# A change to a kernel

A Trainium2 kernel in raw Bass. Each change is traced through the code before it is run; then its result is given, and at the end why.

## The inputs

The reference program's inputs, by name, type and shape:

~~~text
L0_attn_inputs: float32 [4, 1024, 128]
L0_attn_nu_log: float32 [128]
L0_attn_theta_log: float32 [128]
L0_attn_B_re: float32 [128, 128]
L0_attn_B_im: float32 [128, 128]
L0_attn_C_re: float32 [128, 128]
L0_attn_C_im: float32 [128, 128]
L0_attn_D: float32 [128]
L0_attn_gamma_log: float32 [128]
L0_ffn_router_w: float32 [8, 128]
L0_ffn_router_b: float32 [8]
L0_ffn_w1: float32 [8, 1024, 128]
L0_ffn_b1: float32 [8, 1024]
L0_ffn_w2: float32 [8, 128, 512]
L0_ffn_b2: float32 [8, 128]
~~~

## The kernel

This version passes the check below. Parts that the changes do not touch are left out, as marked.

~~~python
from contextlib import ExitStack
from itertools import islice
import concourse.bass as bass
from concourse import mybir
FP32 = mybir.dt.float32
FP16 = mybir.dt.float16
I32 = mybir.dt.int32
ACT = mybir.ActivationFunctionType
ALU = mybir.AluOpType
AX = mybir.AxisListType.X
P = 128
BATCH, SEQ = 4, 1024
TOK = BATCH * SEQ
GT = SEQ // P
NE, HID, TOPK = 8, 512, 2
HB = HID // P
SLOT = 256
NTILE = TOPK * TOK // SLOT + NE - 1
REG = TOK + SLOT
ROWW = P + 2
WS = 16.0
OUTSIDE = 1 << 20
BIG = 3.0e38
# ... lines 24 to 27 left out
EPS = 1e-5
BUFS = 4
LAG = 2
# ... lines 31 to 37 stand in the diff
LATE = BATCH - 1
RANKED, LISTED = 5, 10
HALVES = 2 * BATCH
SEGS = HALVES * NE
WHOLE = [max(0, (TOPK * SEQ // 2 * (h + 1) - NE * (SLOT - 1) + SLOT - 1) // SLOT) for h in range(HALVES - 1)]
# ... lines 43 to 48 stand in the diff
NC = SEQ // CHUNK
CQ = GT // CHUNK
TURNS = SEQ.bit_length() - 1
def macaron_block(nc, x, nu_log, theta_log, b_re, b_im, c_re_t, c_im_t, d_vec, gamma_log,
                  router_t, router_b, w1_t, b1_t, w2_t, b2, out):
    ctx = ExitStack()
    with ctx:
        def sb(name, shape, dt=FP32):
            return ctx.enter_context(nc.sbuf_tensor(name, shape, dt))
        def sem(name):
            return ctx.enter_context(nc.semaphore(name))
# ... lines 60 to 62 left out
        yin = sb("yin", [P, 2, TOPK, GT, P])
        xn = sb("xn", [P, 2, GT, P])
        xnt = sb("xnt", [P, 3, SEQ])
        rows = sb("rows", [P, TOPK, BATCH, GT, ROWW])
# ... lines 67 to 71 left out
        ident = sb("ident", [P, P])
        before = sb("before", [P, P], FP16)
        ones16 = sb("ones16", [P, P], FP16)
        w1h = sb("w1h", [P, NE * 2 * HID], FP16)
# ... lines 76 to 82 stand in the diff
                      for i in range(2)]
        gate_flat, act_flat = [arena[:, 2 * part + i * HB * SLOT:2 * part + (i + 1) * HB * SLOT] for i in range(2)]
        gate, act = [b.rearrange("p (j s) -> p j s", j=HB) for b in (gate_flat, act_flat)]
# ... lines 86 to 107 stand in the diff
        wk = sb("wk", [P, TOPK, GT])
        slotf = sb("slotf", [P, GT, NE])
        slot1 = sb("slot1", [P, TOPK, GT])
        at_slot = sb("at_slot", [P, TOPK, GT, NE])
# ... lines 112 to 123 left out
        tile_row = sb("tile_row", [P, 1])
        entry = sb("entry", [P, NTILE])
        entry_i = sb("entry_i", [SEGS, NTILE], I32)
# ... lines 127 to 135 stand in the diff
        toff_i = sb("toff_i", [SEGS, 2, NTILE], I32)
        tex_i = sb("tex_i", [SEGS, 2, NTILE], I32)
# ... lines 138 to 144 stand in the diff
        padrow = sb("padrow", [P, 2, ROWW])
        meta = sb("meta", [P, METAS, 2, 2])
        meta_i = meta[:, :, :, :].bitcast(I32)
        xt_t = sb("xt_t", [P, STEP, 2, SLOT], FP16)
        yout = sb("yout", [P, OUTS, 2, P])
        b_pow = sb("b_pow", [P, 2, CHUNK, P])
        bt_pow = sb("bt_pow", [P, 2, CHUNK, P])
# ... lines 152 to 166 left out
        def yin_of(f, g):
            if g < 2:
                return yin[:, g, :, :, :]
            if f == 0:
# ... lines 171 to 181 stand in the diff
        up_ps, y_ps, t_ps = bank[0:4], bank[4:6], bank[6:8]
        up_ring = up_ps + [t_ps[1], t_ps[0]]
        rows16 = rows[:, :, :, :, 0:P].bitcast(FP16)
        halves_dram = [r.bitcast(FP16) for r in rows_dram]
# ... lines 186 to 198 stand in the diff
        s_chosen = sem("s_chosen")
        s_btab = sem("s_btab")
# ... lines 201 to 208 left out
        s_lg = sem("s_lg")
        s_dif = sem("s_dif")
        s_edif = sem("s_edif")
        s_oh = sem("s_oh")
        s_rank = sem("s_rank")
        s_slot = sem("s_slot")
        s_sent = [sem(f"s_sent{h}") for h in range(HALVES)]
# ... lines 216 to 221 left out
        s_chain = sem("s_chain")
        s_xt = [sem(f"s_xt{i}") for i in range(STEP)]
        s_meta = [sem(f"s_meta{i}") for i in range(STEP)]
        s_up = [sem(f"s_up{j}") for j in range(HB)]
        s_gate = [sem(f"s_gate{j}") for j in range(HB)]
        s_act = [sem(f"s_act{j}") for j in range(HB)]
# ... lines 228 to 231 left out
        s_landed = sem("s_landed")
        s_done = sem("s_done")
# ... lines 234 to 240 stand in the diff
        s_bt = sem("s_bt")
        s_bu = sem("s_bu")
# ... lines 243 to 252 left out
        number = {inst: n for n, inst in enumerate(order)}
# ... lines 254 to 271 left out
        def up_bank(f, t, j):
            return up_ring[up_turn[f, t, j]]
# ... lines 274 to 279 stand in the diff
        def list_row(n):
            return t_ps[1][0:SEGS, SEGS:SEGS + NTILE] if n == 2 else list_ps[0:SEGS, 0:NTILE]
        def bias_of(n):
            lo, hi = list_of[n]
            at = (t_ps[1] if n == 2 else list_ps)[:, P:P + 2 * HB * (hi - lo)]
            return at.rearrange("p (j t) -> p j t", j=2 * HB)
        list_of = [(0, NTILE), (0, KNOWN), (KNOWN, NTILE)]
        def wait(eng, semaphore, value):
            if not (isinstance(value, int) and value <= 0):
                eng.wait_ge(semaphore, value)
        def expert_tiles(f, tile):
            for t in range(NTILE):
                tile(t, lambda u: f * NTILE + t + u, lambda u, each: each * sent_before(f, t + u))
        block = ctx.enter_context(nc.Block())
# ... lines 294 to 302 stand in the diff
                    sp.dma_start(xres[:, g, ts, :], x[g].rearrange("(p t) d -> p t d", p=P)[:, ts, :])\
                        .then_inc(s_xin[g], 16)
# ... lines 305 to 318 stand in the diff
                    row0 = sp.value_load(pad_i[0:1, f, e:e + 1], min_val=0, max_val=NE * REG - SLOT)
                    sp.dma_start(rows_dram[f][bass.ds(row0, SLOT), :].rearrange("(p r) w -> p r w", r=2),
# ... lines 321 to 324 left out
                def load(t, n, dma):
                    if f > 0 and t == KNOWN:
                        sp.wait_ge(s_tab, 3)
                    row0 = sp.value_load(toff_i[0:1, f, t:t + 1], min_val=0, max_val=NE * REG)
                    for h in range(HALVES):
                        if t == FIRST_OF[h]:
                            sp.wait_ge(s_sent[h], 16 * SENDS * (f + 1))
                    if t == FIRST_OF[HALVES - 1]:
                        sp.wait_ge(s_pad, 16 * (NE + 1) * (f + 1))
                    wait(sp, s_up[HB - 1], n(1 - STEP))
                    sp.dma_start_transpose(xt_t[:, t % STEP, :, :], halves_dram[f][bass.ds(row0, SLOT), 0:2 * P])\
                        .then_inc(s_xt[t % STEP], 16)
                    wait(sp, s_ysent[t % OUTS], 32 * sent_before(f, t + OUTS - METAS, OUTS))
# ... lines 338 to 340 left out
                    if f > 0 and t == KNOWN - NE:
                        sp.wait_ge(s_ends, 1)
# ... lines 343 to 348 left out
                if f == 0:
                    sp.wait_ge(s_turn, 1)
                sp.wait_ge(s_done, f + 1)
                for g in range(BATCH):
                    if g < LATE:
                        tiles = sp.value_load(done_i[0:1, f, g:g + 1], min_val=1, max_val=2 * NTILE)
                        sp.wait_ge(s_landed, tiles)
                    else:
                        sp.wait_ge(s_landed, (f + 1) * NTILE)
                    if g == 2:
                        sp.wait_ge(s_down, (f + 1) * NTILE)
# ... lines 360 to 363 left out
            for g in range(BATCH):
                sp.wait_ge(s_x1, BATCH + g + 1)
                sp.dma_start(out[g].rearrange("(p t) d -> p t d", p=P), xres[:, g, :, :]).then_inc(s_out, 16)
            sp.wait_ge(s_out, 16 * BATCH)
        @block.gpsimd
        def _(pool):
            pool.memset(ident[:, :], 0.0).then_inc(s_pool, 1)
            pool.memset(before[:, :], 1.0).then_inc(s_pool, 1)
            pool.iota(rev_i[:, 0:NE], pattern=[[-1, NE]], base=NE, channel_multiplier=0).then_inc(s_pool, 1)
            pool.iota(rev_i[:, NE:2 * NE], pattern=[[REG, NE]], base=0, channel_multiplier=0).then_inc(s_pool, 1)
            pool.iota(rev_i[:, 2 * NE:], pattern=[[1, 1]], base=0, channel_multiplier=1).then_inc(s_pool, 1)
# ... lines 375 to 381 left out
            pool.memset(ones16[:, :], 1.0).then_inc(s_pool, 1)
# ... lines 383 to 385 left out
            def send_row(f, g, i):
                half, k, t = i // SENDS, i % SENDS // (GT // 2), i // SENDS * (GT // 2) + i % (GT // 2)
# ... lines 388 to 394 stand in the diff
                    out=rows_dram[f], out_offset=bass.IndirectOffsetOnAxis(ap=slot_i[:, k, f, g, t:t + 1], axis=0),
                    in_=rows[:, k, g, t, :], in_offset=None).then_inc(s_sent[2 * g + half], 16)
# ... lines 397 to 430 left out
        def _(act_e):
            def normalise(n):
                kind, f, g = order[n]
                act_e.wait_ge(s_rstd, n + 1)
                if n >= 2:
                    act_e.wait_ge(s_tr, 2 * (n - 1))
                    kind2, f2, g2 = order[n - 2]
                    if kind2 == "ffn":
                        act_e.wait_ge(s_low, f2 * BATCH + g2 + 1)
                for t in range(GT):
                    ins = nc.scalar.activation(xn[:, n % 2, t, :], xres[:, g, t, :], ACT.Identity,
                                               scale=rstd[:, n % 2, t:t + 1], bias=shift[:, n % 2, t:t + 1])
                    if t % 4 == 3:
                        ins.then_inc(s_xn, 1)
            def transposed(n):
                kind, f, g = order[n]
                if kind == "ffn" and f * BATCH + g > 0:
                    act_e.wait_ge(s_logit, f * BATCH + g)
                if kind == "lru" and g >= 2:
                    act_e.wait_ge(s_cx, 2 * (g - 1))
                for c in range(2):
                    act_e.wait_ge(s_tr, 2 * n + c + 1)
                    nc.scalar.copy(xnt[:, xnt_of(n), c * HALF:(c + 1) * HALF], t_ps[c][:, :]).then_inc(s_xnt, 1)
            def high_part(f, g):
                n = number["ffn", f, g]
                act_e.wait_ge(s_xn, 2 * n + 2)
                if f > 0:
                    for half in range(2):
                        act_e.wait_ge(s_sent[2 * g + half], 16 * SENDS)
                nc.scalar.copy(rows16[:, 0, g, :, 0:P], xn[:, n % 2, :, :]).then_inc(s_hi, 1)
# ... lines 461 to 465 left out
                nc.scalar.activation(unused[:, n:n + 1], ones8[:, 0:1], function)
            def second_row(f, g):
# ... lines 468 to 509 stand in the diff
                nc.scalar.copy(bias[:, :, lo:hi], bias_of(n)).then_inc(s_bias, 1)
            def gates(f, t, j, n):
                act_e.wait_ge(s_up[j], n(1))
                nc.scalar.activation(gate[:, j, :], up_bank(f, t, j)[:, 0:SLOT], ACT.Silu, scale=1.0 / WS,
                                     bias=bias[:, j, t:t + 1]).then_inc(s_gate[j], 1)
            def act_high(t, half, n):
                act_e.wait_ge(s_act[2 * half + 1], n(1))
                if half == 0:
                    wait(act_e, s_down, n(1 - BUFS))
                nc.scalar.copy(acth[:, t % BUFS, 2 * half:2 * half + 2, :],
                               act[:, 2 * half:2 * half + 2, :]).then_inc(s_acth[half], 1)
            def weighted(f, t, n, dma):
                act_e.wait_ge(s_meta[t % STEP], dma(STEP, 16))
                wait(act_e, s_ysent[t % OUTS], 32 * sent_before(f, t, OUTS))
                act_e.wait_ge(s_down, n(1))
# ... lines 525 to 528 left out
            def tile(f, t, n, dma):
                if f > 0 and t == KNOWN:
                    act_e.wait_ge(s_bias, 3)
# ... lines 532 to 546 left out
            for f in range(2):
                if f > 0:
                    table_for(ACT.Exp, 2)
                    for i in range(2):
                        act_e.wait_ge(s_btr, i + 1)
                        nc.scalar.copy(bt_pow[:, i, :, :].rearrange("p k d -> p (k d)"), y_ps[i][:, :]).then_inc(s_bt, 1)
                    act_e.wait_ge(s_btr, 3)
                    nc.scalar.copy(k_lag[:, :, :].rearrange("p k d -> p (k d)"), up_ps[3][:, :]).then_inc(s_bt, 1)
# ... lines 555 to 567 left out
                act_e.wait_ge(s_bias, f + 1)
                if f > 0:
                    normalise(number["ffn", 1, LATE])
                act_e.wait_ge(s_tab, f + 1)
# ... lines 572 to 576 left out
        def _(dve):
            count = [0]
            def link(ins):
                count[0] += 1
                ins.then_inc(s_chain, 1)
                dve.wait_ge(s_chain, count[0])
            def linked(ins):
                count[0] += 1
                ins.then_inc(s_chain, 1)
                done = count[0]
                yield
                dve.wait_ge(s_chain, done)
            def together(*chains):
                chains = list(chains)
                while chains:
                    for chain in list(chains):
                        if next(chain, "ended") == "ended":
                            chains.remove(chain)
            V = nc.vector
            def over_e(a):
                return a.unsqueeze(2).to_broadcast([P, GT, NE])
            def over_t(a):
                return a.unsqueeze(1).to_broadcast([P, GT, NE])
# ... lines 600 to 606 stand in the diff
            V.memset(round_up[:, HALVES - 1, :], float(SLOT - 1))
            V.memset(whole[:, 0, :], 0.0)
# ... lines 609 to 614 left out
            for h in range(HALVES):
                V.scalar_tensor_tensor(place[:, h * NE:(h + 1) * NE], rev_f[:, NE:2 * NE], float(NE), rev_f[:, 0:NE],
# ... lines 617 to 632 stand in the diff
                    ins = V.bn_stats(bn[:, t, :], xres[:, g, t, :])
                link(ins)
# ... lines 635 to 637 left out
            def scales(n, count):
# ... lines 639 to 658 left out
            def row_parts(f, g):
                n = number["ffn", f, g]
# ... lines 661 to 690 stand in the diff
                if (f, g) == (1, LATE):
                    yield from exponential(edif[:, q % 2, :], dif[:, q % 2, :], GT)
                else:
                    dve.wait_ge(s_edif, q + 1)
                yield from linked(V.tensor_scalar(den[:, :], edif[:, q % 2, :], 1.0, 2.0 * WS * WS, ALU.add, ALU.mult))
                yield from linked(V.reciprocal(wk[:, 0, :], den[:, :]))
                yield from linked(V.tensor_tensor(wk[:, 1, :], wk[:, 0, :], edif[:, q % 2, :], ALU.mult))
                for k in range(TOPK):
                    ins = V.tensor_copy(rows[:, k, g, :, P + 1:P + 2], wk[:, k, :].unsqueeze(2))
                yield from linked(ins)
            def slots(f, g):
                q = f * BATCH + g
                dve.wait_ge(s_rank, q + 1)
                yield from linked(V.tensor_tensor(slotf[:, :, :],
# ... lines 705 to 711 stand in the diff
                yield from linked(ins)
                for k in range(TOPK):
                    ins = V.tensor_copy(slot_i[:, k, f, g, :], slot1[:, k, :])
                ins.then_inc(s_slot, 1)
            def weights_and_slots(f, g):
                together(row_weights(f, g), slots(f, g))
            def tile_table(n, seqs):
# ... lines 719 to 729 left out
                flat = whole[:, :, :].rearrange("p g e -> p (g e)")
# ... lines 731 to 746 left out
            def tile_list(n, f):
                lo, hi = list_of[n]
                dve.wait_ge(s_listed, n + 1)
                yield from linked(V.tensor_copy(entry_i[:, lo:hi], list_row(n)[:, lo:hi]))
                ins = V.tensor_scalar(tex_i[:, f, lo:hi], entry_i[:, lo:hi], NE - 1, None, ALU.bitwise_and)
                V.tensor_scalar(toff_i[:, f, lo:hi], entry_i[:, lo:hi], NE.bit_length() - 1, None,
                                ALU.logical_shift_right).then_inc(s_tab, 1)
                yield from linked(ins)
                yield from linked(V.tensor_scalar(of_expert[:, lo:hi], tex_i[:, f, lo:hi], expert_at[:, :], None,
                                                  ALU.is_equal))
                V.tensor_tensor(chosen[:, :, lo:hi], of_expert[:, lo:hi].unsqueeze(1).to_broadcast([SEGS, 2 * HB, hi - lo]),
# ... lines 758 to 769 stand in the diff
                yield from linked(V.tensor_scalar(t, src, -87.0, 88.0, ALU.max, ALU.min))
                yield from linked(V.tensor_scalar(k_i, t, LOG2_E, None, ALU.mult))
# ... lines 772 to 787 left out
            angle, turns, half, square, sine, cosine, c_all, s_all = [trig[:, i, :] for i in range(8)]
# ... lines 789 to 926 left out
            def measured(n):
                kind, f, g = order[n]
                dve.wait_ge(s_xin[g], 32)
                for t in range(GT):
                    ins = V.bn_stats(bn[:, t, :], xres[:, g, t, :])
                    if t < GT - 1:
                        yield
                yield from linked(ins)
                for t in range(GT):
                    ins = V.bn_aggr(mv[:, n % 4, t, :], bn[:, t, :])
                    if t < GT - 1:
# ... lines 938 to 972 stand in the diff
                yield 6
                yield from choose(1, LATE)
# ... lines 975 to 988 left out
            def activate(f, t, j, n):
                wait(dve, s_actl[j // 2], n(0))
# ... lines 991 to 993 left out
            def act_low(t, half, n):
                dve.wait_ge(s_acth[half], n(1))
                h2 = slice(2 * half, 2 * half + 2)
                V.tensor_tensor(actl[:, t % BUFS, h2, :], act[:, h2, :], acth[:, t % BUFS, h2, :],
                                ALU.subtract).then_inc(s_actl[half], 1)
            def tile(f, t, n, dma):
# ... lines 1000 to 1014 left out
                activate(f, t, 3, n)
                if f == 0 and t > 0:
# ... lines 1017 to 1024 stand in the diff
                        add_outputs(0, g)
                        statistics(number["lru", 0, g])
# ... lines 1027 to 1031 left out
                    for g in range(BATCH):
                        ffn = number["ffn", 1, g]
# ... lines 1034 to 1057 left out
        def _(pe):
            T = nc.tensor
            def transpose_rows(n):
                for c in range(2):
                    pe.wait_ge(s_xn, 2 * n + c + 1)
                    if n >= 1:
                        pe.wait_ge(s_xnt, 2 * (n - 1) + c + 1)
                    for j in range(4):
                        ins = T.transpose(t_ps[c][:, j * P:(j + 1) * P], xn[:, n % 2, 4 * c + j, :], ident[:, :])
# ... lines 1067 to 1073 stand in the diff
                        pe.wait_ge(s_xnt, 2 * n + (2 if (f, g) == (1, LATE) else 1))
                    if t == GT // 2:
                        pe.wait_ge(s_xnt, 2 * n + 2)
                    ins = T.matmul(logit_bank(f, g)[:, t * NE:(t + 1) * NE], xnt[:, 2, t * P:(t + 1) * P], rwt[:, :],
                                   start=True, stop=True)
                ins.then_inc(s_logit, 1)
            def rank(f, g):
                q = f * BATCH + g
                pe.wait_ge(s_oh, q + 1)
                n = {(0, LATE): 0, (1, LATE - 1): 1, (1, LATE): 2}.get((f, g))
                if n is not None:
                    pe.wait_ge(s_lg, q + 1)
                    T.matmul(count_bank(n)[:, 0:2 * (g + 1) * NE], ones16[:, :],
                             seen[:, f, 1:2 * g + 3, :].rearrange("p g e -> p (g e)"),
                             start=True, stop=True).then_inc(s_cnt, 1)
                if q >= 1:
                    pe.wait_ge(s_slot, q)
                ranks = rank_bank(g)[:, 0:GT * NE].rearrange("p (t e) -> p t e", e=NE)
                T.matmul(ranks, before[:, :], oh[:, q % 2, :, :], start=True, stop=False)
                for t in range(GT - 1):
                    m = GT - 1 - t
                    T.matmul(ranks[:, t + 1:, :], ones16[:, :],
                             oh[:, q % 2, t, :].unsqueeze(1).to_broadcast([P, m, NE]), start=False, stop=False)
                T.matmul(ranks, ones16[:, :], seen[:, f, 2 * g, :].unsqueeze(1).to_broadcast([P, GT, NE]),
                         start=False, stop=True).then_inc(s_rank, 1)
            def tile_row_of(n):
                pe.wait_ge(s_entry, n + 1)
                T.matmul(list_row(n), ones32[:, :], entry[:, :], start=True, stop=True).then_inc(s_listed, 1)
            def bias_rows():
                pe.wait_ge(s_b1u, 1)
                T.transpose(y_ps[0][0:SEGS, 0:P], b1g[:, :, :].rearrange("p e j -> p (e j)"), ident[:, :])\
                    .then_inc(s_b1t, 1)
            def tile_biases(n):
                lo, hi = list_of[n]
# ... lines 1108 to 1110 left out
                T.matmul(bias_of(n), b1t[0:SEGS, :], chosen[:, :, lo:hi], start=True, stop=True).then_inc(s_btab, 1)
# ... lines 1112 to 1114 left out
                             start=True, stop=True)
            pe.wait_ge(s_pool, 9)
# ... lines 1117 to 1129 stand in the diff
                pe.wait_ge(s_bpow, 1)
                pe.wait_ge(s_yout, NTILE)
# ... lines 1132 to 1178 left out
            def up(e_reg, f, t, j):
                for half in range(2):
                    at = pe.snap(e_reg * (2 * HID) + (half * HID + j * P))
                    if half == 0:
                        if up_before[f, t, j] is not None:
                            f_before, t_before, j_before = up_before[f, t, j]
                            pe.wait_ge(s_act[j_before], f_before * NTILE + t_before + 1)
# ... lines 1186 to 1189 left out
                    T.matmul(o, w1h[:, bass.ds(at, P)], xt_t[:, t % STEP, 1, :], start=False, stop=False)
                    ins = T.matmul(o, w1l[:, bass.ds(at, P)], xt_t[:, t % STEP, 0, :], start=False, stop=True)
# ... lines 1192 to 1205 stand in the diff
                    rs = slice(r * P, (r + 1) * P)
                    T.matmul(o, acth[:, t % BUFS, c, rs], w2h[:, bass.ds(at, P)], start=False, stop=False)
# ... lines 1208 to 1212 left out
            for f in range(2):
                b = f * NTILE
                if f > 0:
# ... lines 1216 to 1224 left out
                    for g in range(BATCH):
# ... lines 1226 to 1235 left out
                        if g + 2 < BATCH:
                            transpose_rows(number["lru", 0, g + 2])
# ... lines 1238 to 1245 stand in the diff
                for t in range(NTILE + LAG):
                    if t < NTILE:
# ... lines 1248 to 1300 left out
~~~

## The check

Each version is built for the chip and then run in the instruction-level simulator with its race detector on. The run must end, and the outputs must be finite and agree with the reference within bounds. A version can fail by a data race, a semaphore race, a deadlock, NaN or inf, wrong values, a read of memory that it has not written, or a refusal by the build. The simulator fills memory that was never written with NaN and refuses most reads of bytes that still belong to an earlier tile.

## Change 1, to the kernel above

~~~diff
--- before.py
+++ after.py
@@ -31,7 +31,7 @@
 STEP = 4
 BURSTS = {5: 8, 6: 8}
 METAS, OUTS = 16, 8
-STAGED = 4
+STAGED = 6
 AHEAD_2 = 10
 FIRST_PAUSE, SECOND_PAUSE = 6, 12
 APART = 3
@@ -43,6 +43,7 @@
 FIRST_OF = [0] + WHOLE
 KNOWN = WHOLE[2 * LATE - 1]
 SENDS = TOPK * GT // 2
+NLOW = 32
 NOWHERE = NE * NE * REG + NE - 1
 HALF = SEQ // 2
 CHUNK = 4
@@ -76,7 +77,7 @@
         w1l = sb("w1l", [P, NE * 2 * HID], FP16)
         w2h = sb("w2h", [P, NE * HB * P], FP16)
         w2l = sb("w2l", [P, NE * HB * P], FP16)
-        wst = sb("wst", [P, STAGED, 2 * HID + HB * P])
+        wst = sb("wst", [P, STAGED, 2 * HID])
         arena = wst[:, :, :].rearrange("p i w -> p (i w)")
         part = BUFS * HB * SLOT // 2
         acth, actl = [arena[:, i * part:(i + 1) * part].bitcast(FP16).rearrange("p (i j s) -> p i j s", i=BUFS, j=HB)
@@ -86,22 +87,24 @@
         b1g = sb("b1g", [P, NE, 2 * HB])
         b1t = sb("b1t", [P, P])
         bias = sb("bias", [P, 2 * HB, NTILE])
-        b2p = sb("b2p", [P, NE * P], FP16)
+        b2q = sb("b2q", [P, P], FP16)
+        of_pair = sb("of_pair", [P, NE])
+        pick_e = sb("pick_e", [P, NE, P], FP16)
         rwt = sb("rwt", [P, NE])
         rbb = sb("rbb", [P, NE])
         rev_i = sb("rev_i", [P, 2 * NE + 1], I32)
         rev_f = sb("rev_f", [P, 2 * NE + 1])
         dest_i = sb("dest_i", [P, TOPK, BATCH, GT], I32)
-        lg = sb("lg", [P, GT, NE])
-        m1 = sb("m1", [P, GT])
-        m2 = sb("m2", [P, GT])
-        rr = sb("rr", [P, GT])
-        oh1 = sb("oh1", [P, GT, NE])
-        oh2 = sb("oh2", [P, GT, NE])
-        tmp8 = sb("tmp8", [P, GT, NE])
+        lg = sb("lg", [P, 2, GT, NE])
+        m1 = sb("m1", [P, 2, GT])
+        m2 = sb("m2", [P, 2, GT])
+        rr = sb("rr", [P, 2, GT])
+        oh1 = sb("oh1", [P, 2, GT, NE])
+        oh2 = sb("oh2", [P, 2, GT, NE])
+        tmp8 = sb("tmp8", [P, 2, GT, NE])
         oh = sb("oh", [P, 2, GT, NE], FP16)
         seen = sb("seen", [P, 2, HALVES + 1, NE], FP16)
-        seen1 = sb("seen1", [P, 2, NE])
+        seen1 = sb("seen1", [P, 2, 2, NE])
         dif = sb("dif", [P, 2, GT])
         edif = sb("edif", [P, 2, GT])
         den = sb("den", [P, GT])
@@ -127,9 +130,9 @@
         of_expert = sb("of_expert", [SEGS, NTILE])
         of_block = sb("of_block", [SEGS, 2 * HB])
         expert_at = sb("expert_at", [SEGS, 1])
-        row_i = sb("row_i", [P, 2], I32)
+        row_i = sb("row_i", [P, 3], I32)
+        of_low = sb("of_low", [P, 1])
         of_row = sb("of_row", [SEGS, 1])
-        chosen = sb("chosen", [SEGS, 2 * HB, NTILE])
         ones32 = sb("ones32", [P, SEGS])
         ones8 = sb("ones8", [P, NE])
         unused = sb("unused", [P, 4])
@@ -138,7 +141,6 @@
         pad_i = sb("pad_i", [P, 2, NE], I32)
         needed_i = sb("needed_i", [P, LATE, NE], I32)
         needed = sb("needed", [P, LATE, NE])
-        lacks = sb("lacks", [P, LATE, HALVES - 1, NE], FP16)
         lacking = sb("lacking", [P, LATE, HALVES - 1])
         done = sb("done", [P, LATE])
         done_i = sb("done_i", [P, 2, LATE], I32)
@@ -171,11 +173,22 @@
                 half = arena[:, (g - 2) * TOPK * SEQ:(g - 1) * TOPK * SEQ]
                 return half.rearrange("p (k t d) -> p k t d", k=TOPK, t=GT)
             return xn[:, :, :, :] if g == 2 else xnt[:, 0:2, :].rearrange("p k (t d) -> p k t d", t=GT)
-        b2b = yin[0:2, 0, :, :, :].rearrange("p k t d -> p k (t d)")
-        b2h = yin[0:2, 1, :, :, :].rearrange("p k t d -> p k (t d)").bitcast(FP16)
+        w2st = yin[:, :, :, :, :].rearrange("p i k t d -> p (i k t d)")
+        def w1st(e):
+            if e < STAGED:
+                return wst[:, e, :]
+            flat = yout[:, :, :, :].rearrange("p i r d -> p (i r d)")
+            return flat[:, (e - STAGED) * 2 * HID:(e - STAGED + 1) * 2 * HID]
         rot = [gate_flat[:, i * NC:(i + 1) * NC] for i in range(4)]
         yre, yim = [act_flat[:, i * NC:(i + 1) * NC] for i in range(2)]
+        picks = pick_e[:, :, :].rearrange("p e d -> p (e d)")
         yin_flat = yin[:, :, :, :, :].rearrange("p i k t d -> p (i k t d)")
+        b2s = bt_pow[:, 1, 0, :]
+        b2m = bt_pow[:, 1, 1, :].bitcast(FP16)[:, 0:P]
+        lacks = bt_pow[:, 1, 2:4, :].rearrange("p k d -> p (k d)")[:, 0:LATE * (HALVES - 1) * NE]\
+            .rearrange("p (g h e) -> p g h e", g=LATE, h=HALVES - 1)
+        chosen = bt_pow[0:SEGS, 0, :, :].rearrange("p k d -> p (k d)")[:, 0:2 * HB * NTILE]\
+            .rearrange("p (j t) -> p j t", j=2 * HB)
         scaled = [yin_flat[:, i * P:(i + 1) * P] for i in range(2 * (2 * CHUNK - 1))]
         turned = [yin_flat[:, (i + 8) * NC:(i + 9) * NC] for i in range(2)]
         bank = [ctx.enter_context(nc.psum_tensor(f"bank{i}", [P, 512], FP32)) for i in range(8)]
@@ -186,13 +199,18 @@
         logit_ps, rank_ps, count_ps, list_ps = bank[2], bank[3], bank[0], bank[1]
         s_xin = [sem(f"s_xin{g}") for g in range(BATCH)]
         s_small = sem("s_small")
-        s_w = [sem(f"s_w{i}") for i in range(STAGED)]
+        s_w1 = [sem(f"s_w1_{e}") for e in range(NE)]
+        s_w2 = sem("s_w2")
+        s_pick = sem("s_pick")
+        s_picked = sem("s_picked")
         s_route = sem("s_route")
         s_pool = sem("s_pool")
         s_b2 = sem("s_b2")
         s_ones = sem("s_ones")
-        s_wh = sem("s_wh")
-        s_wl = sem("s_wl")
+        s_w1h = sem("s_w1h")
+        s_w1l = sem("s_w1l")
+        s_w2h = sem("s_w2h")
+        s_w2l = sem("s_w2l")
         s_b1u = sem("s_b1u")
         s_b1t = sem("s_b1t")
         s_b1c = sem("s_b1c")
@@ -234,7 +252,7 @@
         s_ysent = [sem(f"s_ysent{i}") for i in range(OUTS)]
         s_yin = [[sem(f"s_yin{g}_{k}") for k in range(TOPK)] for g in range(BATCH)]
         s_x1 = sem("s_x1")
-        s_row = sem("s_row")
+        s_row = [[sem(f"s_row{g}_{h}") for h in range(2)] for g in range(BATCH)]
         s_bpow = sem("s_bpow")
         s_turn = sem("s_turn")
         s_btr = sem("s_btr")
@@ -274,6 +292,8 @@
         def rank_bank(g):
             return t_ps[0] if g == LATE else rank_ps
         def logit_bank(f, g):
+            if f == 0 and g % 2 == 1:
+                return y_ps[1]
             return t_ps[1] if (f, g) == (1, LATE) else logit_ps
         def count_bank(n):
             return t_ps[1] if n == 2 else count_ps
@@ -294,9 +314,12 @@
         @block.sync
         def _(sp):
             route = [(rwt[:, :], router_t), (rbb[:, :], router_b.partition_broadcast(P))]
-            small = [(b1g[:, :, :], b1_t), (b2b[:, 0, :], b2.partition_broadcast(2)),
+            small = [(b1g[:, :, :], b1_t), (b2s[0:NE, :], b2.rearrange("(e d) -> e d", e=NE)),
+                     (b2s[NLOW:NLOW + NE, :], b2.rearrange("(e d) -> e d", e=NE)),
                      (b_pow[:, 0, 0, :], b_re), (b_pow[:, 1, 0, :], b_im), (c_pow[:, 0, 0, :], c_re_t), (c_pow[:, 1, 0, :], c_im_t),
                      (vec[:, 0:1], nu_log), (vec[:, 1:2], theta_log), (vec[:, 3:4], d_vec), (vec[:, 2:3], gamma_log)]
+            def load_w1(e):
+                sp.dma_start(w1st(e), w1_t[:, e, :]).then_inc(s_w1[e], 16)
             for g in range(BATCH):
                 for c in range(2):
                     ts = slice(c * GT // 2, (c + 1) * GT // 2)
@@ -305,14 +328,15 @@
                 if g == 0:
                     for dst, src in route:
                         sp.dma_start(dst, src).then_inc(s_route, 16)
-            for e in range(NE):
-                if e == STAGED:
-                    for dst, src in small:
-                        sp.dma_start(dst, src).then_inc(s_small, 16)
-                if e >= STAGED:
-                    sp.wait_ge(s_wl, 2 * (e - STAGED + 1))
-                sp.dma_start(wst[:, e % STAGED, 0:2 * HID], w1_t[:, e, :]).then_inc(s_w[e % STAGED], 16)
-                sp.dma_start(wst[:, e % STAGED, 2 * HID:], w2_t[:, e, :]).then_inc(s_w[e % STAGED], 16)
+                if 1 <= g < LATE:
+                    load_w1(g - 1)
+            for e in range(2, NE):
+                load_w1(e)
+            for dst, src in small:
+                sp.dma_start(dst, src).then_inc(s_small, 16)
+            for i in range(NE // 2):
+                sp.dma_start(w2st[:, i * 2 * HB * P:(i + 1) * 2 * HB * P].rearrange("p (e w) -> p e w", e=2),
+                             w2_t[:, 2 * i:2 * i + 2, :]).then_inc(s_w2, 16)
             for f in range(2):
                 sp.wait_ge(s_tab, f + 1)
                 def pad(e):
@@ -388,7 +412,7 @@
                 if i == 0:
                     pool.wait_ge(s_slot, f * BATCH + g + 1)
                 if k == 1 and t % (GT // 2) == 0:
-                    pool.wait_ge(s_row, 2 * (f * BATCH + g) + half + 1)
+                    pool.wait_ge(s_row[g][half], 16 * (f + 1))
                 if i in (FIRST_PAUSE, SECOND_PAUSE) and g + 1 < (BATCH if f == 0 else LATE):
                     pool.wait_ge(s_logit if i == FIRST_PAUSE else s_rank, f * BATCH + g + 2)
                 pool.indirect_dma_start(
@@ -468,42 +492,49 @@
                 act_e.wait_ge(s_low, f * BATCH + g + 1)
                 for half in range(2):
                     ts = slice(half * GT // 2, (half + 1) * GT // 2)
-                    nc.scalar.copy(rows16[:, 1, g, ts, :], rows16[:, 0, g, ts, :]).then_inc(s_row, 1)
+                    act_e.dma_start(rows16[:, 1, g, ts, :], rows16[:, 0, g, ts, :]).then_inc(s_row[g][half], 16)
             def exp_dif(f, g):
                 q = f * BATCH + g
                 act_e.wait_ge(s_dif, q + 1)
                 nc.scalar.activation(edif[:, q % 2, :], dif[:, q % 2, :], ACT.Exp).then_inc(s_edif, 1)
             def weight_high(e):
-                act_e.wait_ge(s_w[e % STAGED], 32 * (e // STAGED + 1))
-                nc.scalar.mul(w1h[:, e * 2 * HID:(e + 1) * 2 * HID], wst[:, e % STAGED, 0:2 * HID], WS).then_inc(s_wh, 1)
-                nc.scalar.mul(w2h[:, e * HB * P:(e + 1) * HB * P], wst[:, e % STAGED, 2 * HID:], WS).then_inc(s_wh, 1)
+                act_e.wait_ge(s_w1[e], 16)
+                nc.scalar.mul(w1h[:, e * 2 * HID:(e + 1) * 2 * HID], w1st(e), WS).then_inc(s_w1h, 1)
+            def second_high(i):
+                if i == 0:
+                    act_e.wait_ge(s_w2, 16 * (NE // 2))
+                at = slice(i * 2 * HB * P, (i + 1) * 2 * HB * P)
+                nc.scalar.mul(w2h[:, at], w2st[:, at], WS).then_inc(s_w2h, 1)
             act_e.wait_ge(s_ones, 1)
             table_for(ACT.Exp, 0)
-            def second_bias():
-                act_e.wait_ge(s_small, 16 * 10)
-                nc.scalar.mul(b2b[:, 1, :], b2b[:, 0, :], WS * WS).then_inc(s_b2, 1)
-                act_e.wait_ge(s_b2, 1)
-                nc.scalar.copy(b2h[:, 0, 0:NE * P], b2b[:, 1, :]).then_inc(s_b2, 1)
-                act_e.wait_ge(s_b2, 2)
-                nc.scalar.mul(b2h[:, 1, 0:NE * P], b2h[:, 0, 0:NE * P], ident[0:2, 0:1]).then_inc(s_b2, 1)
+            act_e.wait_ge(s_pick, 1)
+            nc.scalar.copy(pick_e[:, :, :], of_pair[:, :].unsqueeze(2).to_broadcast([P, NE, P])).then_inc(s_picked, 1)
+            weight_high(0)
             rows_of(0, 0)
-            for g in range(BATCH):
-                if g + 1 < BATCH:
-                    normalise(number["ffn", 0, g + 1])
-                    high_part(0, g + 1)
-                    if g > 0:
-                        weight_high(g - 1)
-                    transposed(number["ffn", 0, g + 1])
-                else:
-                    second_bias()
-                    for e in range(BATCH - 2, NE - 3):
-                        weight_high(e)
-                exp_dif(0, g)
-                second_row(0, g)
+            for g in range(1, BATCH):
+                normalise(number["ffn", 0, g])
+                if g < LATE:
+                    high_part(0, g)
+                transposed(number["ffn", 0, g])
+                if g == 1:
+                    exp_dif(0, 0)
+                if g < LATE:
+                    second_row(0, g - 1)
+                    weight_high(2 * g - 1)
+                    weight_high(2 * g)
+            high_part(0, LATE)
+            weight_high(5)
+            exp_dif(0, 1)
+            exp_dif(0, 2)
+            second_row(0, 2)
             act_e.wait_ge(s_b1t, 1)
             nc.scalar.copy(b1t[0:SEGS, :], y_ps[0][0:SEGS, 0:P]).then_inc(s_b1c, 1)
-            for e in range(NE - 3, NE):
+            for e in range(6, NE):
                 weight_high(e)
+            exp_dif(0, LATE)
+            for i in range(NE // 2):
+                second_high(i)
+            second_row(0, LATE)
             def list_biases(n):
                 lo, hi = list_of[n]
                 act_e.wait_ge(s_btab, n + 1)
@@ -600,7 +631,7 @@
             V.memset(ones8[:, :], 1.0).then_inc(s_ones, 1)
             V.memset(seen[:, :, 0, :], 0.0)
             link(V.memset(padrow[:, :, :], 0.0))
-            link(V.memset(b2p[:, :], 0.0))
+            V.memset(b2q[:, :], 0.0)
             link(V.memset(padrow[:, :, P:P + 1].bitcast(I32), OUTSIDE))
             V.memset(ones32[:, :], 1.0)
             V.memset(round_up[:, 0:HALVES - 1, :], 0.0)
@@ -617,16 +648,19 @@
                                        ALU.mult, ALU.subtract)
             V.tensor_scalar(tile_row[:, :], rev_f[:, 2 * NE:], float(NE * SLOT), float(NE), ALU.mult, ALU.add)
             V.tensor_scalar(row_i[:, 0:1], rev_i[:, 2 * NE:], NE.bit_length() - 1, None, ALU.logical_shift_right)
+            V.tensor_scalar(row_i[:, 2:3], rev_i[:, 2 * NE:], NLOW - 1, None, ALU.bitwise_and)
             link(V.tensor_scalar(row_i[:, 1:2], rev_i[:, 2 * NE:], NE - 1, None, ALU.bitwise_and))
+            V.tensor_copy(of_low[:, :], row_i[:, 2:3])
             V.tensor_copy(expert_at[:, :], row_i[0:SEGS, 0:1])
             V.tensor_copy(of_row[:, :], row_i[0:SEGS, 1:2])
-            V.tensor_scalar(of_block[:, :], rev_f[0:SEGS, 0:NE], -1.0, float(NE), ALU.mult, ALU.add)
-            for k in range(TOPK):
-                for g in range(BATCH):
-                    ins = V.tensor_copy(rows[:, k, g, :, P:P + 1].bitcast(I32),
-                                        dest_i[:, k, g, :].unsqueeze(2))
-            link(ins)
-            link(V.tensor_scalar(of_block[:, :], of_block[:, :], of_row[:, :], None, ALU.is_equal))
+            link(V.tensor_scalar(of_pair[:, :], rev_f[:, 0:NE], -1.0, float(NE), ALU.mult, ALU.add))
+            V.tensor_scalar(of_block[:, :], of_pair[0:SEGS, :], of_row[:, :], None, ALU.is_equal)
+            V.tensor_scalar(of_pair[:, :], of_pair[:, :], of_low[:, :], None, ALU.is_equal).then_inc(s_pick, 1)
+            def destinations():
+                for k in range(TOPK):
+                    for g in range(BATCH):
+                        V.tensor_copy(rows[:, k, g, :, P:P + 1].bitcast(I32), dest_i[:, k, g, :].unsqueeze(2))
+                        yield
             def measure(n):
                 kind, f, g = order[n]
                 for t in range(GT):
@@ -661,30 +695,34 @@
                 dve.wait_ge(s_hi, f * BATCH + g + 1)
                 V.tensor_tensor(rows16[:, 0, g, :, P:2 * P], xn[:, n % 2, :, :], rows16[:, 0, g, :, 0:P],
                                 ALU.subtract).then_inc(s_low, 1)
-            def pick(o, m):
-                yield from linked(V.tensor_reduce(m[:, :], lg[:, :, :], AX, ALU.max))
-                yield from linked(V.tensor_tensor(tmp8[:, :, :], lg[:, :, :], over_e(m[:, :]), ALU.is_ge))
-                yield from linked(V.tensor_tensor(tmp8[:, :, :], tmp8[:, :, :], over_t(rev_f[:, 0:NE]), ALU.mult))
-                yield from linked(V.tensor_reduce(rr[:, :], tmp8[:, :, :], AX, ALU.max))
-                yield from linked(V.tensor_tensor(o[:, :, :], tmp8[:, :, :], over_e(rr[:, :]), ALU.is_equal))
+            def pick(o, m, i):
+                yield from linked(V.tensor_reduce(m[:, i, :], lg[:, i, :, :], AX, ALU.max))
+                yield from linked(V.tensor_tensor(tmp8[:, i, :, :], lg[:, i, :, :], over_e(m[:, i, :]), ALU.is_ge))
+                yield from linked(V.tensor_tensor(tmp8[:, i, :, :], tmp8[:, i, :, :], over_t(rev_f[:, 0:NE]), ALU.mult))
+                yield from linked(V.tensor_reduce(rr[:, i, :], tmp8[:, i, :, :], AX, ALU.max))
+                yield from linked(V.tensor_tensor(o[:, i, :, :], tmp8[:, i, :, :], over_e(rr[:, i, :]), ALU.is_equal))
             def choose(f, g):
                 q = f * BATCH + g
+                i = q % 2
                 dve.wait_ge(s_logit, q + 1)
-                yield from linked(V.tensor_tensor(lg[:, :, :], logit_bank(f, g)[:, 0:GT * NE].rearrange("p (t e) -> p t e", e=NE),
+                yield from linked(V.tensor_tensor(lg[:, i, :, :], logit_bank(f, g)[:, 0:GT * NE].rearrange("p (t e) -> p t e", e=NE),
                                      over_t(rbb[:, :]), ALU.add))
-                yield from pick(oh1, m1)
-                yield from linked(V.scalar_tensor_tensor(lg[:, :, :].rearrange("p t e -> p (t e)"),
-                                            oh1[:, :, :].rearrange("p t e -> p (t e)"), -BIG,
-                                            lg[:, :, :].rearrange("p t e -> p (t e)"), ALU.mult, ALU.add))
-                yield from pick(oh2, m2)
-                V.tensor_tensor(dif[:, q % 2, :], m2[:, :], m1[:, :], ALU.subtract).then_inc(s_dif, 1)
-                V.tensor_tensor(oh[:, q % 2, :, :], oh1[:, :, :], oh2[:, :, :], ALU.add).then_inc(s_oh, 1)
+                yield from pick(oh1, m1, i)
+                yield from linked(V.scalar_tensor_tensor(lg[:, i, :, :].rearrange("p t e -> p (t e)"),
+                                            oh1[:, i, :, :].rearrange("p t e -> p (t e)"), -BIG,
+                                            lg[:, i, :, :].rearrange("p t e -> p (t e)"), ALU.mult, ALU.add))
+                yield from pick(oh2, m2, i)
+                V.tensor_tensor(dif[:, i, :], m2[:, i, :], m1[:, i, :], ALU.subtract).then_inc(s_dif, 1)
+                V.tensor_tensor(oh[:, i, :, :], oh1[:, i, :, :], oh2[:, i, :, :], ALU.add).then_inc(s_oh, 1)
+                yield
                 dve.wait_ge(s_oh, q + 1)
                 for half in range(2):
-                    ins = V.tensor_reduce(seen1[:, half, :],
-                                          oh[:, q % 2, 0:(half + 1) * GT // 2, :].rearrange("p t e -> p e t"), AX, ALU.add)
+                    ins = V.tensor_reduce(seen1[:, i, half, :],
+                                          oh[:, i, 0:(half + 1) * GT // 2, :].rearrange("p t e -> p e t"), AX, ALU.add)
                 yield from linked(ins)
-                V.tensor_tensor(seen[:, f, 2 * g + 1:2 * g + 3, :], seen1[:, :, :],
+                if g > 0:
+                    dve.wait_ge(s_lg, q)
+                V.tensor_tensor(seen[:, f, 2 * g + 1:2 * g + 3, :], seen1[:, i, :, :],
                                 seen[:, f, 2 * g, :].unsqueeze(1).to_broadcast([P, 2, NE]), ALU.add).then_inc(s_lg, 1)
             def row_weights(f, g):
                 q = f * BATCH + g
@@ -705,7 +743,7 @@
                                                   rank_bank(g)[:, 0:GT * NE].rearrange("p (t e) -> p t e", e=NE),
                                                   over_t(rev_f[:, NE:2 * NE]), ALU.add))
                 for k, o in enumerate((oh1, oh2)):
-                    ins = V.tensor_tensor(at_slot[:, k, :, :], slotf[:, :, :], o[:, :, :], ALU.mult)
+                    ins = V.tensor_tensor(at_slot[:, k, :, :], slotf[:, :, :], o[:, q % 2, :, :], ALU.mult)
                 yield from linked(ins)
                 for k in range(TOPK):
                     ins = V.tensor_reduce(slot1[:, k, :], at_slot[:, k, :, :], AX, ALU.add)
@@ -758,12 +796,20 @@
                                 of_block[:, :].unsqueeze(2).to_broadcast([SEGS, 2 * HB, hi - lo]), ALU.mult)\
                     .then_inc(s_chosen, 1)
             def weight_low(e):
-                for i, (hi, lo, a, b) in enumerate(((w1h, w1l, 0, 2 * HID), (w2h, w2l, 2 * HID, 2 * HID + HB * P))):
-                    w = b - a
-                    dve.wait_ge(s_wh, 2 * e + i + 1)
-                    wait(dve, s_wl, 2 * e + i)
-                    V.scalar_tensor_tensor(lo[:, e * w:(e + 1) * w], wst[:, e % STAGED, a:b], WS, hi[:, e * w:(e + 1) * w],
-                                           ALU.mult, ALU.subtract).then_inc(s_wl, 1)
+                dve.wait_ge(s_w1h, e + 1)
+                wait(dve, s_w1l, e)
+                at = slice(e * 2 * HID, (e + 1) * 2 * HID)
+                V.scalar_tensor_tensor(w1l[:, at], w1st(e), WS, w1h[:, at], ALU.mult, ALU.subtract).then_inc(s_w1l, 1)
+            def second_low(i):
+                dve.wait_ge(s_w2h, i + 1)
+                wait(dve, s_w2l, i)
+                at = slice(i * 2 * HB * P, (i + 1) * 2 * HB * P)
+                V.scalar_tensor_tensor(w2l[:, at], w2st[:, at], WS, w2h[:, at], ALU.mult, ALU.subtract).then_inc(s_w2l, 1)
+            def second_bias():
+                V.tensor_scalar(b2q[0:NE, :], b2s[0:NE, :], WS * WS, None, ALU.mult)
+                link(V.tensor_scalar(b2m[NLOW:NLOW + NE, :], b2s[NLOW:NLOW + NE, :], WS * WS, None, ALU.mult))
+                V.scalar_tensor_tensor(b2q[NLOW:NLOW + NE, :], b2s[NLOW:NLOW + NE, :], WS * WS, b2m[NLOW:NLOW + NE, :],
+                                       ALU.mult, ALU.subtract).then_inc(s_b2, 1)
             def exponential(dst, src, w):
                 t, k, acc = [ex[:, i, 0:w] for i in range(3)]
                 k_i, two_k = [ex_i[:, i, 0:w] for i in range(2)]
@@ -938,35 +984,34 @@
                         yield
                 yield from linked(ins)
             together(measured(0))
-            together(scales(0, 1))
-            together(measured(1))
+            together(scales(0, 1), measured(1), destinations())
             together(scales(1, 1), measured(2))
+            together(measured(3))
+            row_parts(0, 0)
             dve.wait_ge(s_route, 16 * 2)
-            row_parts(0, 0)
-            together(measured(3))
             together(choose(0, 0), scales(2, 1))
-            weights_and_slots(0, 0)
+            together(row_weights(0, 0), slots(0, 0), scales(3, 1))
             row_parts(0, 1)
-            together(choose(0, 1), scales(3, 1))
-            weights_and_slots(0, 1)
             weight_low(0)
+            weight_low(1)
+            weight_low(2)
             row_parts(0, 2)
-            together(choose(0, 2))
-            weight_low(1)
-            dve.wait_ge(s_small, 16 * 10)
+            dve.wait_ge(s_small, 16 * 11)
             V.tensor_scalar(b1g[:, :, HB:2 * HB], b1g[:, :, HB:2 * HB], WS, None, ALU.mult).then_inc(s_b1u, 1)
-            weights_and_slots(0, 2)
+            together(choose(0, 1), choose(0, 2))
+            weight_low(3)
+            weight_low(4)
+            together(row_weights(0, 1), slots(0, 1), choose(0, 3))
+            together(tile_table(0, BATCH), row_weights(0, 2), slots(0, 2))
+            weight_low(5)
+            together(tile_list(0, 0))
+            weight_low(6)
+            weight_low(7)
             row_parts(0, 3)
-            together(choose(0, 3))
-            together(tile_table(0, BATCH))
-            weight_low(2)
-            together(tile_list(0, 0))
-            dve.wait_ge(s_b2, 3)
-            link(V.tensor_tensor(b2b[:, 0, :], b2b[:, 1, :], b2h[:, 0, 0:NE * P], ALU.subtract))
-            V.scalar_tensor_tensor(b2p[0:2, :], b2b[:, 0, :], ident[0:2, 1:2], b2h[:, 1, 0:NE * P],
-                                   ALU.mult, ALU.add).then_inc(s_b2, 1)
-            for e in range(3, NE):
-                weight_low(e)
+            together(row_weights(0, LATE), slots(0, LATE))
+            second_bias()
+            for i in range(NE // 2):
+                second_low(i)
             tables, late = recurrence_tables(), None
             def late_sequence():
                 row_parts(1, LATE)
@@ -1017,8 +1062,6 @@
                     background(tables, 4)
                 if f > 0 and t > 2:
                     background(late, 8)
-                if f == 0 and t == 0:
-                    weights_and_slots(0, LATE)
             for f in range(2):
                 if f > 0:
                     for g in range(2):
@@ -1067,7 +1110,9 @@
                     ins.then_inc(s_tr, 1)
             def logits(f, g):
                 n, q = number["ffn", f, g], f * BATCH + g
-                if q >= 1:
+                if f == 0:
+                    wait(pe, s_oh, q - 1)
+                else:
                     pe.wait_ge(s_oh, q)
                 for t in range(GT):
                     if t == 0:
@@ -1117,13 +1162,18 @@
             idle_products(26)
             transpose_rows(0)
             pe.wait_ge(s_route, 16 * 2)
-            for g in range(BATCH):
-                logits(0, g)
-                if g + 1 < BATCH:
-                    transpose_rows(g + 1)
-                rank(0, g)
-                if g == 2:
-                    bias_rows()
+            logits(0, 0)
+            transpose_rows(1)
+            rank(0, 0)
+            logits(0, 1)
+            transpose_rows(2)
+            logits(0, 2)
+            transpose_rows(3)
+            rank(0, 1)
+            bias_rows()
+            logits(0, 3)
+            rank(0, 2)
+            rank(0, 3)
             tile_row_of(0)
             tile_biases(0)
             def lru_matrices():
@@ -1192,14 +1242,16 @@
                 ins.then_inc(s_up[j], 1)
             def down(e_reg, t, c, n):
                 if c == 0:
+                    if t == 0:
+                        pe.wait_ge(s_w2l, NE // 2)
+                        pe.wait_ge(s_b2, 1)
                     wait(pe, s_yout, n(-1))
                 if c % 2 == 0:
                     pe.wait_ge(s_actl[c // 2], n(1))
                 if c == 0:
                     bias_at = pe.snap(e_reg * P)
-                    for r in range(2):
-                        T.matmul(y_ps[t % 2][:, r * P:(r + 1) * P], ones16[:, :], b2p[:, bass.ds(bias_at, P)],
-                                 start=(r == 0), stop=False)
+                    T.matmul(y_ps[t % 2][:, 0:2 * P].rearrange("p (r d) -> p r d", r=2), picks[0:2 * NLOW, bass.ds(bias_at, P)],
+                             b2q[0:2 * NLOW, :].unsqueeze(1).to_broadcast([2 * NLOW, 2, P]), start=True, stop=False)
                 at = pe.snap(e_reg * (HB * P) + c * P)
                 for r in range(2):
                     o = y_ps[t % 2][:, r * P:(r + 1) * P]
@@ -1238,8 +1290,8 @@
                     tile_row_of(1)
                     tile_biases(1)
                 else:
-                    pe.wait_ge(s_wl, 2 * NE)
-                    pe.wait_ge(s_b2, 4)
+                    pe.wait_ge(s_w1l, NE)
+                    pe.wait_ge(s_picked, 1)
                 pe.wait_ge(s_tab, f + 1)
                 pe.wait_ge(s_bias, f + 1)
                 expert = {0: expert_of(f, 0)}
~~~

### Trace

1. The hunks, in order.
- STAGED 4→6 and NLOW=32. `wst` becomes [P,6,2*HID]. `b2p` gives way to `b2q`, `of_pair` and `pick_e`.
- `lg,m1,m2,rr,oh1,oh2,tmp8,seen1` gain a two-way index. `row_i` has 3 columns and `of_low` is new.
- `chosen`, `lacks`, `b2s` and `b2m` become views of `bt_pow`. `w2st` is `yin`, and `w1st(6..7)` is `yout`.
- Semaphores: `s_w`, `s_wh`, `s_wl` split into w1/w2 sets; `s_pick`, `s_picked` are new; `s_row` becomes 4×2 semaphores.
- `logit_bank` puts odd g of f=0 in `y_ps[1]`.
- Sync: loads reordered, 11 small DMAs. Pool: waits `s_row[g][half]`.
- ScalarE: `second_row` becomes a DMA; weights and `exp_dif` are reordered.
- VectorE: `destinations`, `choose`, `weight_low`, `second_low`, `second_bias`, new start order; late slots leave tile 0.
- TensorE: new logits/rank order, bias through `picks`, new waits.

2. Space and view sizes. `wst` stays 4*1536 = 6*1024 = 6144 floats, and `arena` needs 2*2048 + 2*1024 = 6144. Per partition, growth is about 288 B (b2q, of_pair, net of b2p against pick_e), 1024 B (lg, oh1, oh2, tmp8), 96 B and 64 B. Against it go `chosen` (8*39*4 = 1248 B) and `lacks` (336 B), so the total shrinks. `chosen` as a view needs 312 of 512 floats. `lacks` needs 3*7*8 = 168 of 256. `w1st(7)` ends at 2048 = OUTS*2*P. `w2st` is 4096 = 8*512.

3. Is the bias product right? `rev_f` holds NE-e, so `of_pair` first holds e, then (e == p & 31), true at p=e and p=32+e. `b2q` was zeroed; rows 0..7 get fp16(256*b2), rows 32..39 the residue against `b2m`, which is rounded the same way. A K=64 product adds both. Output is [P,2,P], 256 columns in one bank, and one `start=True` covers both r. The residue instruction's two SBUF inputs both start at partition 32, one quadrant. `b2q` is guarded by `s_b2`≥1 and `pick_e` by `s_picked`≥1.

4. `of_block` reads `of_pair`, and the next instruction overwrites it in place. The overwrite follows on VectorE's strict FIFO, the queue order the Trainium skill gives in "TensorE: Matmul & The Clock Gate"; it is a write after a read, not a read of fresh data. The inputs `of_low` and `of_row` precede the linked `of_pair` write. Probably harmless, a small residue of doubt about the detector.

5. Small DMAs: b1g, b2s twice, four matrices, four vectors = 11, matching `16 * 11`. A stale 160 in an unprinted line cannot be excluded, but none is seen.

6. `second_row` as a DMA: it waits `s_low`≥q+1, and the low part itself waited `s_hi`, so both source halves are complete. Each half posts 16 to its own semaphore; Pool waits 16*(f+1). "DMA: Bandwidth & Descriptors" in the Trainium skill says only the full increment means landed, one semaphore per slot; that is satisfied. At f=1 `high_part` waits `s_sent` of both halves, which follow Pool's `s_row` wait, so neither the old DMA's read nor its write is open.

7. Logit banks. logits(0,0) bank 2; (0,1) bank 5; (0,2) bank 2 after `s_oh`≥1, choose(0,0) having read it; (0,3) bank 5 after `s_oh`≥2. f=1 waits `s_oh`≥q. bias_rows uses bank 4. No conflict.

8. Could interleaved choose(0,1) and choose(0,2) expose `seen`? rank(0,2) reads `seen[:,0,4]`, written by choose(0,1) after choose(0,2) raises `s_oh` to 3. So `s_oh`≥3 does not cover it. But rank also does `pe.wait_ge(s_slot, q)` with q=2, and slots(0,1) follows both chains. choose(0,2)'s own read waits `s_lg`≥2, and choose(0,1) emits that increment earlier in the same round. rank(0,3) has s_lg≥4 for the counts.

9. slots(0,1) and choose(0,3) share `oh1[:,1]`. slots reads it in its second step; choose writes it in its sixth. `oh[:,1]` is read by rank(0,1), whose `s_rank`≥2 wait is emitted in the first round before choose's ops. `edif[:,1]` is read by row_weights in its first and third steps; `s_dif`=4 comes far later.

10. Deadlock walk. ScalarE: transposed(2) needs s_logit 2, satisfied after transposed(1); normalise(3) needs s_low 2, given by row_parts(0,1). VectorE blocks at s_logit 3: TensorE's logits(0,2) needs only s_oh 1 and s_xnt. transposed(3) needs s_tr 8 from transpose_rows(3), which precedes rank(0,1). Then s_edif 2 comes from exp_dif(0,1). choose(0,3) needs s_logit 4; TensorE passes rank(0,1) (s_oh 2, s_slot 1) and bias_rows (s_b1u already given).

11. tile_table(0) presumably waits for the count product in rank(0,3); before it rank(0,2) needs s_slot 2, already given, and the count product precedes the s_slot 3 wait. slots(0,2) then frees rank(0,3). tile_list then has tile_row_of. row_parts(0,3) needs s_hi 4, given before weight_high(5). exp_dif(0,3) and second_high need nothing later from VectorE. Pool's pauses need s_logit and s_rank only. No cycle.

12. Late ranks sit in `t_ps[0]`, an up bank. slots(0,LATE) formerly ran inside tile 0 on VectorE and now precedes all tiles, so whatever event guarded it still follows it. `s_w1l`=8 itself does not guard it; the deciding `up` lines are partly left out.

13. Staging reuse. up waits `s_w1l`≥8, so gate/act/acth writes come after all reads of `wst`. yout's first write follows a down, which waits `s_w2l`≥4, later on VectorE than weight_low(7). yin scratch for the recurrence follows second_low(3), which waited `s_w2h`.

14. `bt_pow` reuse. In f=0 the views are read before ScalarE's copies, which follow `s_btr`. In f=1, `chosen` is written after TensorE's tile_row_of(1), issued after the LRU loop. `lacks` is written by tiles_needed(1); whether LRU 3's product from `bt_pow` precedes that write stands in left-out lines. This is the riskiest reuse. `lacks` going to FP32 only widens it.

15. Weighing: every printed dependency closes. The riskiest new access is rank(0,2)'s read of `seen`, closed by `pe.wait_ge(s_slot, q)`. Unseen orderings on `bt_pow` are the main remaining risk and would be a data race. The forecast is a pass.

Verdict before the run: it passes the check (chance of passing: 73 in 100).

### Result

The version failed with a data race.

~~~text
RaceCondition: Single-core race (core 0)
WRITE(of_pair) without proper synchronization with prior op READ(of_pair) which is DVE instruction #31, but this WRITE is only synchronized with DVE instructions through #30.
Prior Instruction I-4857 : DVE TensorScalarPtr wait:S[s_chain]>=5 out=[dt.float32@of_block_set:[[8, 64], [1, 8]]] in=[dt.float32@of_pair_set:[[8, 64], [1, 8]], dt.float32@of_row_set:[[1, 64], [1, 1]]] op0=AluOpType.is_equal reverse0=False op1=AluOpType.bypass reverse1=False apply_transpose=False is_tensor_scalar_addr=False is_scalar_tensor_tensor=False is_tensor_tensor_scan=False negate_second_output=False 
Current Instruction I-4858 : DVE TensorScalarPtr out=[dt.float32@of_pair_set:[[8, 128], [1, 8]]] in=[dt.float32@of_pair_set:[[8, 128], [1, 8]], dt.float32@of_low_set:[[1, 128], [1, 1]]] op0=AluOpType.is_equal reverse0=False op1=AluOpType.bypass reverse1=False apply_transpose=False is_tensor_scalar_addr=False is_scalar_tensor_tensor=False is_tensor_tensor_scan=False negate_second_output=False  update:S[s_pick]++1
~~~

## Trying a fix

Step 4 found this overwrite and judged it probably harmless. #31, I-4857, reads `of_pair` for `of_block`; the write I-4858 is synchronized only through #30, the linked `of_pair` write. Linking #31 supplies the missing wait. No other printed place shows the slip.

~~~diff
--- before.py
+++ after.py
@@ -655,5 +655,5 @@
             V.tensor_copy(of_row[:, :], row_i[0:SEGS, 1:2])
             link(V.tensor_scalar(of_pair[:, :], rev_f[:, 0:NE], -1.0, float(NE), ALU.mult, ALU.add))
-            V.tensor_scalar(of_block[:, :], of_pair[0:SEGS, :], of_row[:, :], None, ALU.is_equal)
+            link(V.tensor_scalar(of_block[:, :], of_pair[0:SEGS, :], of_row[:, :], None, ALU.is_equal))
             V.tensor_scalar(of_pair[:, :], of_pair[:, :], of_low[:, :], None, ALU.is_equal).then_inc(s_pick, 1)
             def destinations():
~~~

The link makes the read of `of_pair` raise `s_chain`, and VectorE waits for that count before the in-place comparison, so the write is ordered after #31. `link` counts its own increment, so later chain counts stay right and no tensor grows. The first fault stopped the run early; a hidden race on the `bt_pow` views or a late rank bank, whose guards rest partly on left-out lines, remains possible. A pass is more likely than not. Chance of passing: 70 in 100.

The patched version passed the check.

The run confirms that the missing order was the read of `of_pair` before its overwrite, and no further fault shows under this check; the patched version was not run on a chip. The patch cures the fault with one real wait and gives up only the issue of the two comparisons back to back. Writing the second comparison to a tensor of its own, and pointing ScalarE's `pick_e` copy at it, would be another place to mend.

## Why change 1 failed

The rule that decides comes from the message: program order on VectorE does not count for the checker; completion of the reader must be waited for, in a write after a read too.

Whether a chip would be harmed is open: the Trainium skill, in "TensorE: Matmul & The Clock Gate", calls VectorE a strict FIFO, and its VectorE page measures stale data for a same-engine read after a write, which does not settle this write after a read.

The trace in hindsight. Step 4 stood on the very pair that failed and closed it wrongly. It said the overwrite "follows on VectorE's strict FIFO" and was "Probably harmless, a small residue of doubt about the detector". It assumed, without a test, that queue order satisfies the check for a write after a read.

The printed code showed the gap: `link` is what adds `ins.then_inc(s_chain, 1)` and `dve.wait_ge`, and the new `of_block` line had neither. The removed line `link(V.tensor_scalar(of_block[:, :], of_block[:, :], of_row[:, :], None, ALU.is_equal))` had both.

Step 15 then said "every printed dependency closes", which is false, since the printed pair of step 4 does not close under this check, and named `bt_pow` as the main remaining risk. The patched version keeps that `bt_pow` reuse unchanged and passes, so it was not a fault under this check.

To carry over. When a change makes one VectorE instruction read a buffer that the next VectorE instruction overwrites, look for an increment on the reader, or on a VectorE compute instruction after it (not on a nop or another sequencer instruction), and a wait for that increment before the writer, or for an explicit drain between the two. In this kernel one `link` on the last of several instructions serves those before it as well. Under this checker, queue order on the engine does not close a write after a read.
